# A change to a kernel

A Trainium2 kernel in Tile for eight cores. Each change is traced through the code before it is run; then its result is given, and at the end why.

## The inputs

From the reference program:

~~~python
kernel_name = 'mk_adj_resnorm_d4_adj_r2_50ebd6'
~~~

The reference program's inputs, by name, type and shape, before any split over the cores:

~~~text
x: bfloat16 [2048, 256]
adj: bfloat16 [2048, 2048]
L0_gnn_t: bfloat16 [1]
L0_gnn_weight: bfloat16 [256, 256]
L2_gnn_Wq: bfloat16 [256, 2048]
L2_gnn_Wk: bfloat16 [256, 2048]
L2_gnn_Wv: bfloat16 [256, 2048]
L2_gnn_Wout: bfloat16 [2048, 256]
L3_gnn_weight: bfloat16 [256, 256]
L3_gnn_bias: bfloat16 [256]
~~~

## The kernel

This version passes the check below.

~~~python
import numpy as np
import ml_dtypes
import concourse.bass as bass
import concourse.tile as tile
from concourse import mybir
BF = mybir.dt.bfloat16
F32 = mybir.dt.float32
ALU = mybir.AluOpType
ACTF = mybir.ActivationFunctionType
GROUPS = [list(range(8))]
EPS = 1e-5
def input_shard_spec():
    return {"L2_gnn_Wout": (("core_a", "core_b", "hbm"), None)}
def kernel(tc, ins, outs):
    nc = tc.nc
    out = outs[0]
    ident_np = np.eye(128, dtype=np.float32).astype(ml_dtypes.bfloat16)
    sel_np = np.zeros((128, 2, 4, 128), np.float32)
    for p in range(128):
        for b in range(2):
            for j in range(4):
                sel_np[p, b, j, 64 * b + 4 * (p % 16) + j] = 1.0
    sel_np = sel_np.reshape(128, 1024).astype(ml_dtypes.bfloat16)
    ident_d = nc.inline_tensor(ident_np, name="ident_c")
    sel_d = nc.inline_tensor(sel_np, name="sel_c")
    def dep(later, earlier):
        tc.add_manual_dep(later.ins, earlier.ins.name,
                          mybir.DependencyInfo(mybir.DependencyClass.Sync, mybir.DependencyReason.DATA),
                          reason="dma order")
    with tc.sbuf_pool(name="sb", bufs=1) as sb, tc.sbuf_pool(name="wk", bufs=3) as wk, \
            tc.psum_pool(name="ps", bufs=1) as ps:
        def T(shape, name, dt=BF, tag=None):
            return sb.tile(shape, dt, name=name, tag=tag or name)
        def bank(tag, dt=F32, bufs=1):
            return ps.tile([128, 512] if dt == F32 else [128, 1024], dt, name=f"bank_{tag}", tag=tag, bufs=bufs)
        pid = nc.sync.partition_id()
        ident = T([128, 128], "ident")
        adjR = T([128, 2, 2048], "adjR", tag="r3")
        xs = T([128, 2, 8, 256], "xs", tag="r0")
        xo = T([128, 2, 256], "xo")
        W0 = T([128, 2, 256], "W0")
        W3 = T([128, 2, 256], "W3")
        tt = T([128, 1], "tt")
        Wq = T([128, 2, 2048], "Wq")
        Wk = T([128, 2, 2048], "Wk")
        Wv = T([128, 2, 2048], "Wv", tag="r4")
        Wo = T([128, 2, 256], "Wo")
        sel = T([128, 2, 4, 128], "sel")
        biasb = T([128, 256], "biasb")
        adj = ins["adj"]
        x = ins["x"]
        xv = x[:, :].rearrange("(rh p c) d -> p rh c d", rh=2, c=8)
        nc.scalar.dma_start(out=ident[:], in_=ident_d[:, :])
        nc.scalar.dma_start(out=xs[:, 0], in_=xv[:, 0])
        aown = adj[bass.ds(pid * 256, 256), :].rearrange("(t p) m -> t p m", t=2)
        for nt in range(2):
            nc.sync.dma_start(out=adjR[:, nt, :], in_=aown[nt])
        nc.sync.dma_start(out=xs[:, 1], in_=xv[:, 1])
        xown = x[bass.ds(pid * 256, 256), :].rearrange("(t p) m -> t p m", t=2)
        for nt in range(2):
            nc.sync.dma_start(out=xo[:, nt, :], in_=xown[nt])
        nc.scalar.dma_start(out=W0[:], in_=ins["L0_gnn_weight"][:, :].rearrange("(k p) e -> p k e", p=128))
        nc.scalar.dma_start(out=tt[:], in_=ins["L0_gnn_t"][None, :].to_broadcast([128, 1]))
        nc.sync.dma_start(out=Wv[:], in_=ins["L2_gnn_Wv"][:, :].rearrange("(k p) e -> p k e", p=128))
        nc.sync.dma_start(out=Wo[:], in_=ins["L2_gnn_Wout"][:, :].rearrange("(k p) e -> p k e", p=128))
        nc.sync.dma_start(out=Wk[:], in_=ins["L2_gnn_Wk"][:, :].rearrange("(k p) e -> p k e", p=128))
        wq_dma = nc.sync.dma_start(out=Wq[:], in_=ins["L2_gnn_Wq"][:, :].rearrange("(k p) e -> p k e", p=128))
        x1s = T([128, 2, 258], "x1s")
        x1g = T([128, 8, 2, 258], "x1g", tag="rx")
        ETo = T([128, 4, 16, 64], "ETo", tag="r5")
        ETg = [T([128, 8, 16, 64], f"ETg{q}") for q in range(4)]
        part = [T([128, 4, 256], f"part{q}", tag=f"part{q % 2}") for q in range(4)]
        recv = [T([128, 4, 256], f"recv{q}") for q in range(4)]
        x3s = T([128, 2, 256], "x3s")
        x3g = [T([128, 8, 256], f"x3g{t}") for t in range(2)]
        ys = T([128, 2, 256], "ys")
        yg = [T([128, 8, 256], f"yg{t}") for t in range(2)]
        wz = T([128, 512], "wz")
        nc.vector.memset(wz[:], 0.0)
        pw = bank("M")
        for _ in range(9):
            nc.tensor.matmul(pw[:], lhsT=wz[:, 0:128], rhs=wz[:], start=True, stop=True)
        mhalf = T([128, 2], "mhalf", F32)
        nc.gpsimd.memset(mhalf[:], -0.5)
        nc.gpsimd.memset(x1s[:, :, 256:257], 1.0)
        nc.gpsimd.memset(x1s[:, :, 257:258], 0.0)
        ttf = T([128, 1], "ttf", F32)
        omt = T([128, 1], "omt", F32)
        def vec_copy(o, i):
            nc.vector.tensor_copy(o, i)
        def act_copy(o, i):
            nc.scalar.copy(o, i)
        def layernorm(v, o, lo=0, hi=128):
            st = wk.tile([128, 6], F32, name="ln_st")
            mv = wk.tile([128, 2], F32, name="ln_mv")
            rstd = wk.tile([128, 1], F32, name="ln_rstd")
            nc.vector.bn_stats(st[lo:hi], v)
            nc.vector.bn_aggr(mv[lo:hi], st[lo:hi])
            nc.vector.tensor_scalar(rstd[lo:hi], mv[lo:hi, 1:2], EPS, None, ALU.add)
            nc.gpsimd.tensor_tensor(rstd[lo:hi], rstd[lo:hi], mhalf[lo:hi, 0:1], ALU.pow)
            return nc.vector.tensor_scalar(o, v, mv[lo:hi, 0:1], rstd[lo:hi], ALU.subtract, ALU.mult)
        shared = [x1g[:]] + [e[:] for e in ETg] + [r[:] for r in recv] + [g[:] for g in x3g] + [g[:] for g in yg]
        with tc.collective(replica_groups=GROUPS, shared_outs=shared, sems=15) as cc:
            sem = list(cc.sems)
            def gather(dst, src, pat):
                s = sem.pop(0)
                r = cc.remote_dma_broadcast_einops(dst, src, remote_sem=s, repeat=pat)
                cc.wait_inc(s, 16, acquire=[dst])
                return cc.last_trigger
            adjT = T([128, 16, 256], "adjT", tag="rA")
            for k4 in range(4):
                pt = bank("A", BF, 3)
                for kk in range(4):
                    kt = k4 * 4 + kk
                    rh, c = kt // 8, kt % 8
                    for nt in range(2):
                        st = 1024 * rh + c
                        nc.tensor.transpose(pt[:, kk * 256 + nt * 128: kk * 256 + nt * 128 + 128],
                                            adjR[:, nt, st: st + 1017: 8], ident[:])
                (vec_copy if k4 % 2 else act_copy)(adjT[:, k4 * 4:k4 * 4 + 4, :], pt[:].rearrange("p (k n) -> p k n", k=4))
            nc.vector.tensor_copy(ttf[:], tt[:])
            nc.vector.tensor_scalar(omt[:], ttf[:], -1.0, 1.0, ALU.mult, ALU.add)
            xoT = T([128, 2, 256], "xoT", F32)
            pt = bank("A", BF, 3)
            for dt in range(2):
                for nt in range(2):
                    nc.tensor.transpose(pt[:, dt * 256 + nt * 128: dt * 256 + nt * 128 + 128],
                                        xo[:, nt, dt * 128:dt * 128 + 128], ident[:])
            nc.scalar.activation(xoT[:], pt[:, 0:512].rearrange("p (a b) -> p a b", a=2), ACTF.Copy, scale=omt[:])
            zT = T([128, 2, 256], "zT")
            pz = [bank(f"O{dt}") for dt in range(2)]
            for kt in range(16):
                for dt in range(2):
                    nc.tensor.matmul(pz[dt][:, 0:256], lhsT=xs[:, kt // 8, kt % 8, dt * 128:dt * 128 + 128],
                                     rhs=adjT[:, kt, :], start=(kt == 0), stop=(kt == 15))
            for dt in range(2):
                nc.vector.scalar_tensor_tensor(zT[:, dt, :], pz[dt][:, 0:256], ttf[:], xoT[:, dt, :], ALU.mult, ALU.add)
            ln1 = None
            for nt in range(2):
                py = bank(f"O{2 + nt}")
                for dt in range(2):
                    nc.tensor.matmul(py[:, 0:256], lhsT=zT[:, dt, nt * 128:nt * 128 + 128], rhs=W0[:, dt, :],
                                     start=(dt == 0), stop=(dt == 1))
                v = wk.tile([128, 256], F32, name="v")
                nc.vector.tensor_add(v[:], py[:, 0:256], xo[:, nt, :])
                ln1 = layernorm(v[:], x1s[:, nt, 0:256])
            gather(x1g[:], x1s[:], "R p t f -> S p R t f")
            dep(wq_dma, ln1)
            cnt = T([128, 2], "cnt", F32)
            rcnt = T([128, 2], "rcnt", F32)
            inc = T([128, 2, 2048], "inc", tag="r2")
            for nt in range(2):
                nc.vector.tensor_scalar(inc[:, nt, :], adjR[:, nt, :], 0.0, 0.0, ALU.is_gt, ALU.add,
                                        accum_out=cnt[:, nt:nt + 1])
                nc.vector.tensor_scalar(rcnt[:, nt:nt + 1], cnt[:, nt:nt + 1], 1e-24, None, ALU.max)
                nc.gpsimd.tensor_tensor(rcnt[:, nt:nt + 1], rcnt[:, nt:nt + 1], mhalf[:, 0:1], ALU.pow)
                nc.vector.tensor_scalar(inc[:, nt, :], inc[:, nt, :], rcnt[:, nt:nt + 1], None, ALU.mult)
                nc.vector.tensor_tensor(inc[:, nt, :], inc[:, nt, :], adjR[:, nt, :], ALU.add)
            incT = T([128, 16, 256], "incT", tag="r3")
            for k4 in range(4):
                pt = bank("A", BF, 3)
                for kk in range(4):
                    kt = k4 * 4 + kk
                    for nt in range(2):
                        nc.tensor.transpose(pt[:, kk * 256 + nt * 128: kk * 256 + nt * 128 + 128],
                                            inc[:, nt, kt * 128:kt * 128 + 128], ident[:])
                (vec_copy if k4 % 2 else act_copy)(incT[:, k4 * 4:k4 * 4 + 4, :], pt[:].rearrange("p (k n) -> p k n", k=4))
            gat = []
            for q in range(4):
                a = adjT[:, :, 64 * q:64 * q + 64]
                eT = wk.tile([128, 16, 64], BF, name="eT", bufs=2)
                eq = wk.tile([128, 16, 64], BF, name="eq", bufs=2)
                nc.scalar.activation(eT[:], a, ACTF.Exp, scale=2.0)
                nc.vector.tensor_scalar(eq[:], a, 0.0, None, ALU.is_equal)
                nc.vector.tensor_tensor(ETo[:, q], eT[:], eq[:], ALU.subtract)
                gat.append(gather(ETg[q][:], ETo[:, q], "R p k i -> S p R k i"))
            adjC = T([128, 8, 2, 256], "adjC", tag="rA")
            late = []
            acol = adj[:, bass.ds(pid * 256, 256)].rearrange("(r t p) j -> t p r j", t=2, p=128)
            for nt in range(2):
                late.append(nc.sync.dma_start(out=adjC[:, :, nt, :], in_=acol[nt]))
            late.append(nc.sync.dma_start(out=sel[:], in_=sel_d[:, :].rearrange("p (b j m) -> p b j m", b=2, j=4)))
            late.append(nc.sync.dma_start(out=W3[:], in_=ins["L3_gnn_weight"][:, :].rearrange("(k p) e -> p k e", p=128)))
            late.append(nc.sync.dma_start(out=biasb[:], in_=ins["L3_gnn_bias"][None, :].to_broadcast([128, 256])))
            for d in late:
                dep(d, gat[0])
            WvT = T([128, 8, 2, 256], "WvT", tag="r0")
            for c2 in range(4):
                pt = bank("A", BF, 3)
                for cc_ in range(2):
                    c = 2 * c2 + cc_
                    for dpt in range(2):
                        for dt in range(2):
                            o = cc_ * 512 + dpt * 256 + dt * 128
                            nc.tensor.transpose(pt[:, o:o + 128],
                                                Wv[:, dt, c * 256 + dpt * 128:c * 256 + dpt * 128 + 128], ident[:])
                (vec_copy if c2 % 2 else act_copy)(WvT[:, 2 * c2:2 * c2 + 2], pt[:].rearrange("p (c a b) -> p c a b", c=2, a=2))
            Wvo = T([128, 2, 8, 256], "Wvo", tag="r4")
            for c2 in range(4):
                for dt in range(2):
                    pw = bank(f"O{2 + dt}")
                    for cc_ in range(2):
                        c = 2 * c2 + cc_
                        for dpt in range(2):
                            nc.tensor.matmul(pw[:, cc_ * 256:cc_ * 256 + 256], lhsT=WvT[:, c, dpt, dt * 128:dt * 128 + 128],
                                             rhs=Wo[:, dpt, :], start=(dpt == 0), stop=(dpt == 1))
                    (vec_copy if dt % 2 else act_copy)(Wvo[:, dt, 2 * c2:2 * c2 + 2, :], pw[:].rearrange("p (c e) -> p c e", c=2))
            x2o = T([128, 2, 256], "x2o")
            rdeg = T([128, 2], "rdeg", F32)
            for nt in range(2):
                p1 = bank(f"O{nt}")
                for kt in range(16):
                    nc.tensor.matmul(p1[:, 0:257], lhsT=incT[:, kt, nt * 128:nt * 128 + 128],
                                     rhs=x1g[:, kt // 2, kt % 2, 0:257], start=(kt == 0), stop=(kt == 15))
                nc.vector.reciprocal(rdeg[:, nt:nt + 1], p1[:, 256:257])
                v = wk.tile([128, 256], F32, name="v")
                nc.vector.scalar_tensor_tensor(v[:], p1[:, 0:256], rdeg[:, nt:nt + 1], x1s[:, nt, 0:256],
                                               ALU.mult, ALU.add)
                layernorm(v[:], x2o[:, nt, :])
            x2T = T([128, 2, 256], "x2T")
            x2Tq = T([128, 2, 256], "x2Tq")
            pt = bank("A", BF, 3)
            for nt in range(2):
                for dt in range(2):
                    nc.tensor.transpose(pt[:, dt * 256 + nt * 128:dt * 256 + nt * 128 + 128],
                                        x2o[:, nt, dt * 128:dt * 128 + 128], ident[:])
            vec_copy(x2T[:], pt[:, 0:512].rearrange("p (a b) -> p a b", a=2))
            for dt in range(2):
                act_copy(x2Tq[:, dt, :].rearrange("p (q r i) -> p r q i", q=4, r=8),
                         pt[:, dt * 256:dt * 256 + 256].rearrange("p (r q i) -> p r q i", q=4, r=8))
            KT = T([128, 2, 8, 256], "KT", tag="r0")
            QT = T([128, 2, 2048], "QT", tag="r2")
            Vp = T([128, 2, 8, 257], "Vp", tag="rx")
            nc.gpsimd.memset(Vp[:, :, :, 256:257], 1.0)
            def proj_t(W, dst, c2, dpt, ev):
                pk = bank("A", F32, 3)
                for cc_ in range(2):
                    c = 2 * c2 + cc_
                    for dt in range(2):
                        nc.tensor.matmul(pk[:, cc_ * 256:cc_ * 256 + 256],
                                         lhsT=W[:, dt, c * 256 + dpt * 128:c * 256 + dpt * 128 + 128],
                                         rhs=x2T[:, dt, :], start=(dt == 0), stop=(dt == 1))
                ev(dst[:, dpt, 2 * c2:2 * c2 + 2, :], pk[:].rearrange("p (c r) -> p c r", c=2))
            def proj_q(q, dpt, ev):
                pk = bank("A", F32, 3)
                for c in range(8):
                    for dt in range(2):
                        nc.tensor.matmul(pk[:, c * 64:c * 64 + 64],
                                         lhsT=Wq[:, dt, c * 256 + dpt * 128:c * 256 + dpt * 128 + 128],
                                         rhs=x2Tq[:, dt, q * 64:q * 64 + 64], start=(dt == 0), stop=(dt == 1))
                ev(QT[:, dpt, q * 512:q * 512 + 512].rearrange("p (x c) -> p c x", c=8),
                   pk[:].rearrange("p (c x) -> p c x", c=8))
            def proj_v(c2, rh, ev):
                pk = bank("A", F32, 3)
                for dt in range(2):
                    nc.tensor.matmul(pk[:], lhsT=x2T[:, dt, rh * 128:rh * 128 + 128],
                                     rhs=Wvo[:, dt, 2 * c2:2 * c2 + 2, :], start=(dt == 0), stop=(dt == 1))
                ev(Vp[:, rh, 2 * c2:2 * c2 + 2, 0:256], pk[:].rearrange("p (c e) -> p c e", c=2))
            x3o = T([128, 2, 256], "x3o")
            g0 = T([128, 2, 256], "g0", F32)
            GT = T([128, 2, 256], "GT")
            dis = T([128, 2], "dis", F32)
            def degrees():
                pd = bank("M")
                for jt in range(2):
                    for kt in range(16):
                        nc.tensor.matmul(pd[:, jt:jt + 1], lhsT=adjC[:, kt // 2, kt % 2, jt * 128:jt * 128 + 128],
                                         rhs=x1s[:, 0, 256:257], start=(kt == 0), stop=(kt == 15))
                nc.vector.tensor_copy(dis[:], pd[:, 0:2])
                nc.gpsimd.tensor_tensor(dis[:], dis[:], mhalf[:], ALU.pow)
            def tail(q):
                b, nt = q % 2, q // 2
                lo, hi = 64 * b, 64 * b + 64
                pm = bank("M")
                for j in range(4):
                    nc.tensor.matmul(pm[:, 0:256], lhsT=sel[:, b, j, :], rhs=recv[q][:, j, :], start=(j == 0), stop=(j == 3))
                v = wk.tile([128, 256], F32, name="v")
                nc.vector.tensor_add(v[lo:hi], pm[lo:hi, 0:256], x2o[lo:hi, nt, :])
                layernorm(v[lo:hi], x3o[lo:hi, nt, :], lo, hi)
                nc.vector.tensor_scalar(x3s[lo:hi, nt, :], x3o[lo:hi, nt, :], dis[lo:hi, nt:nt + 1], None, ALU.mult)
                gather(x3g[nt][lo:hi], x3s[lo:hi, nt, :], "R p d -> S p R d")
            def aggregate(nt):
                pg = bank("M")
                for dt in range(2):
                    for r in range(8):
                        nc.tensor.matmul(pg[:, dt * 256:dt * 256 + 256], lhsT=x3g[nt][:, r, dt * 128:dt * 128 + 128],
                                         rhs=adjC[:, r, nt, :], start=(r == 0), stop=(r == 7))
                if nt == 0:
                    nc.vector.tensor_copy(g0[:], pg[:].rearrange("p (a b) -> p a b", a=2))
                else:
                    nc.vector.tensor_add(GT[:], pg[:].rearrange("p (a b) -> p a b", a=2), g0[:])
            def score(q, kt):
                rh, c = kt
                S = bank("A", F32, 3)
                for dpt in range(2):
                    nc.tensor.matmul(S[:], lhsT=KT[:, dpt, c, rh * 128:rh * 128 + 128],
                                     rhs=QT[:, dpt, q * 512:q * 512 + 512], start=(dpt == 0), stop=(dpt == 1))
                ex = wk.tile([128, 512], BF, name="ex")
                P = wk.tile([128, 512], BF, name="P", bufs=4)
                nc.scalar.activation(ex[:], S[:], ACTF.Exp, scale=1.0 / 16.0)
                nc.vector.tensor_tensor(P[:].rearrange("p (r i) -> p r i", r=8), ex[:].rearrange("p (r i) -> p r i", r=8),
                                        ETg[q][:, :, rh * 8 + c, :], ALU.mult)
                return P
            Ob = {}
            def pv(q, n, kt, P):
                rh, c = kt
                if n == 0:
                    Ob[q] = [bank(f"O{j}") for j in range(4)]
                for j in range(4):
                    nc.tensor.matmul(Ob[q][j][:, 0:257], lhsT=P[:, j::4], rhs=Vp[:, rh, c, :],
                                     start=(n == 0), stop=(n == 15))
                if n < 15:
                    return
                rs = wk.tile([128, 4], F32, name="rs")
                for j in range(4):
                    nc.vector.reciprocal(rs[:, j:j + 1], Ob[q][j][:, 256:257])
                    if j % 2:
                        nc.vector.tensor_scalar(part[q][:, j, :], Ob[q][j][:, 0:256], rs[:, j:j + 1], None, ALU.mult)
                    else:
                        nc.scalar.activation(part[q][:, j, :], Ob[q][j][:, 0:256], ACTF.Copy, scale=rs[:, j:j + 1])
                s = sem.pop(0)
                cc.remote_dma_broadcast_einops(recv[q][:], part[q][:], remote_sem=s, rearrange="R (S i) j d -> S (R i) j d")
                cc.wait_inc(s, 16, acquire=[recv[q][:]])
            order = [(rh, 2 * c2 + cc_) for c2 in range(4) for rh in range(2) for cc_ in range(2)]
            for dpt in range(2):
                proj_t(Wk, KT, 0, dpt, act_copy if dpt else vec_copy)
            for dpt in range(2):
                proj_q(0, dpt, act_copy if dpt else vec_copy)
            for rh in range(2):
                proj_v(0, rh, act_copy if rh else vec_copy)
            pend = []
            for q in range(4):
                for n, kt in enumerate(order):
                    if q == 0 and n % 4 == 1 and n // 4 < 3:
                        for dpt in range(2):
                            proj_t(Wk, KT, n // 4 + 1, dpt, act_copy if dpt else vec_copy)
                    if q == 0 and n % 4 == 3 and n // 4 < 3:
                        for rh in range(2):
                            proj_v(n // 4 + 1, rh, act_copy if rh else vec_copy)
                    if q < 3 and n in (12, 14):
                        proj_q(q + 1, (n - 12) // 2, vec_copy)
                    if q == 0 and n == 10:
                        degrees()
                    pend.append((q, n, kt, score(q, kt)))
                    if len(pend) > 2:
                        pv(*pend.pop(0))
                    if q >= 1 and n == 6:
                        tail(q - 1)
                    if q == 2 and n == 12:
                        aggregate(0)
            for a in pend:
                pv(*a)
            tail(3)
            aggregate(1)
            xb = T([128, 2, 256], "xb", F32)
            for jt in range(2):
                py = bank(f"O{jt}")
                for dt in range(2):
                    nc.tensor.matmul(py[:, 0:256], lhsT=GT[:, dt, jt * 128:jt * 128 + 128], rhs=W3[:, dt, :], start=(dt == 0), stop=(dt == 1))
                nc.vector.tensor_add(xb[:, jt, :], x3o[:, jt, :], biasb[:])
                v = wk.tile([128, 256], F32, name="v")
                nc.vector.scalar_tensor_tensor(v[:], py[:, 0:256], dis[:, jt:jt + 1], xb[:, jt, :], ALU.mult, ALU.add)
                layernorm(v[:], ys[:, jt, :])
                gather(yg[jt][:], ys[:, jt, :], "R p d -> S p R d")
                ov = out[:, :].rearrange("(r t p) d -> p r t d", t=2, p=128)
                nc.sync.dma_start(out=ov[:, :, jt, :], in_=yg[jt][:])
~~~

## The check

Each version is built for the chip and then run in the instruction-level simulator with its race detector on. The run must end, and the outputs must be finite and agree with the reference within bounds. A version can fail by a data race, a semaphore race, a deadlock, NaN or inf, wrong values, a read of memory that it has not written, or a refusal by the build. The simulator fills memory that was never written with NaN and refuses most reads of bytes that still belong to an earlier tile. Tile gives a tile its slot at its first write; tiles of one tag take their slots in the order in which the code first writes them, while other ready work may be reordered; a deadlock over slots is found when the kernel is built.

## Change 1, to the kernel above

~~~diff
--- before.py
+++ after.py
@@ -9,6 +9,8 @@
 ACTF = mybir.ActivationFunctionType
 GROUPS = [list(range(8))]
 EPS = 1e-5
+ORD = [(rh, 2 * c2 + cc_) for c2 in range(4) for rh in range(2) for cc_ in range(2)]
+ESHIFT = 40.0
 def input_shard_spec():
     return {"L2_gnn_Wout": (("core_a", "core_b", "hbm"), None)}
 def kernel(tc, ins, outs):
@@ -53,24 +55,26 @@
         nc.scalar.dma_start(out=ident[:], in_=ident_d[:, :])
         nc.scalar.dma_start(out=xs[:, 0], in_=xv[:, 0])
         aown = adj[bass.ds(pid * 256, 256), :].rearrange("(t p) m -> t p m", t=2)
+        xown = x[bass.ds(pid * 256, 256), :].rearrange("(t p) m -> t p m", t=2)
         for nt in range(2):
             nc.sync.dma_start(out=adjR[:, nt, :], in_=aown[nt])
         nc.sync.dma_start(out=xs[:, 1], in_=xv[:, 1])
-        xown = x[bass.ds(pid * 256, 256), :].rearrange("(t p) m -> t p m", t=2)
         for nt in range(2):
             nc.sync.dma_start(out=xo[:, nt, :], in_=xown[nt])
         nc.scalar.dma_start(out=W0[:], in_=ins["L0_gnn_weight"][:, :].rearrange("(k p) e -> p k e", p=128))
         nc.scalar.dma_start(out=tt[:], in_=ins["L0_gnn_t"][None, :].to_broadcast([128, 1]))
+        nc.sync.dma_start(out=Wo[:], in_=ins["L2_gnn_Wout"][:, :].rearrange("(k p) e -> p k e", p=128))
         nc.sync.dma_start(out=Wv[:], in_=ins["L2_gnn_Wv"][:, :].rearrange("(k p) e -> p k e", p=128))
-        nc.sync.dma_start(out=Wo[:], in_=ins["L2_gnn_Wout"][:, :].rearrange("(k p) e -> p k e", p=128))
-        nc.sync.dma_start(out=Wk[:], in_=ins["L2_gnn_Wk"][:, :].rearrange("(k p) e -> p k e", p=128))
-        wq_dma = nc.sync.dma_start(out=Wq[:], in_=ins["L2_gnn_Wq"][:, :].rearrange("(k p) e -> p k e", p=128))
+        wkv = ins["L2_gnn_Wk"][:, :].rearrange("(k p) e -> p k e", p=128)
+        late1 = [nc.sync.dma_start(out=Wk[:, :, 0:512], in_=wkv[:, :, 0:512]),
+                 nc.sync.dma_start(out=Wq[:], in_=ins["L2_gnn_Wq"][:, :].rearrange("(k p) e -> p k e", p=128)),
+                 nc.sync.dma_start(out=Wk[:, :, 512:2048], in_=wkv[:, :, 512:2048])]
         x1s = T([128, 2, 258], "x1s")
-        x1g = T([128, 8, 2, 258], "x1g", tag="rx")
+        x1g = [T([128, 8, 258], f"x1g{t}", tag=f"rx{t}") for t in range(2)]
         ETo = T([128, 4, 16, 64], "ETo", tag="r5")
         ETg = [T([128, 8, 16, 64], f"ETg{q}") for q in range(4)]
-        part = [T([128, 4, 256], f"part{q}", tag=f"part{q % 2}") for q in range(4)]
-        recv = [T([128, 4, 256], f"recv{q}") for q in range(4)]
+        recvA = T([128, 3, 4, 256], "recvA")
+        recvB = T([128, 4, 256], "recvB")
         x3s = T([128, 2, 256], "x3s")
         x3g = [T([128, 8, 256], f"x3g{t}") for t in range(2)]
         ys = T([128, 2, 256], "ys")
@@ -81,7 +85,11 @@
         for _ in range(9):
             nc.tensor.matmul(pw[:], lhsT=wz[:, 0:128], rhs=wz[:], start=True, stop=True)
         mhalf = T([128, 2], "mhalf", F32)
+        esh = T([128, 1], "esh", F32)
+        ones = T([128, 1], "ones")
         nc.gpsimd.memset(mhalf[:], -0.5)
+        nc.gpsimd.memset(esh[:], ESHIFT)
+        nc.gpsimd.memset(ones[:], 1.0)
         nc.gpsimd.memset(x1s[:, :, 256:257], 1.0)
         nc.gpsimd.memset(x1s[:, :, 257:258], 0.0)
         ttf = T([128, 1], "ttf", F32)
@@ -90,7 +98,7 @@
             nc.vector.tensor_copy(o, i)
         def act_copy(o, i):
             nc.scalar.copy(o, i)
-        def layernorm(v, o, lo=0, hi=128):
+        def stats(v, lo=0, hi=128):
             st = wk.tile([128, 6], F32, name="ln_st")
             mv = wk.tile([128, 2], F32, name="ln_mv")
             rstd = wk.tile([128, 1], F32, name="ln_rstd")
@@ -98,8 +106,10 @@
             nc.vector.bn_aggr(mv[lo:hi], st[lo:hi])
             nc.vector.tensor_scalar(rstd[lo:hi], mv[lo:hi, 1:2], EPS, None, ALU.add)
             nc.gpsimd.tensor_tensor(rstd[lo:hi], rstd[lo:hi], mhalf[lo:hi, 0:1], ALU.pow)
-            return nc.vector.tensor_scalar(o, v, mv[lo:hi, 0:1], rstd[lo:hi], ALU.subtract, ALU.mult)
-        shared = [x1g[:]] + [e[:] for e in ETg] + [r[:] for r in recv] + [g[:] for g in x3g] + [g[:] for g in yg]
+            return mv[lo:hi, 0:1], rstd[lo:hi]
+        def norm(o, v, m, r):
+            return nc.vector.tensor_scalar(o, v, m, r, ALU.subtract, ALU.mult)
+        shared = [g[:] for g in x1g] + [e[:] for e in ETg] + [recvA[:], recvB[:]] + [g[:] for g in x3g] + [g[:] for g in yg]
         with tc.collective(replica_groups=GROUPS, shared_outs=shared, sems=15) as cc:
             sem = list(cc.sems)
             def gather(dst, src, pat):
@@ -107,83 +117,107 @@
                 r = cc.remote_dma_broadcast_einops(dst, src, remote_sem=s, repeat=pat)
                 cc.wait_inc(s, 16, acquire=[dst])
                 return cc.last_trigger
+            def exchange(dst, src):
+                s = sem.pop(0)
+                cc.remote_dma_broadcast_einops(dst, src, remote_sem=s, rearrange="R (S i) j d -> S (R i) j d")
+                cc.wait_inc(s, 16, acquire=[dst])
             adjT = T([128, 16, 256], "adjT", tag="rA")
-            for k4 in range(4):
-                pt = bank("A", BF, 3)
-                for kk in range(4):
-                    kt = k4 * 4 + kk
-                    rh, c = kt // 8, kt % 8
-                    for nt in range(2):
+            adjTv = adjT[:].rearrange("p (a r b) n -> p r a b n", a=4, r=2)
+            cnt = T([128, 2], "cnt", F32)
+            rcnt = T([128, 2], "rcnt", F32)
+            inc = T([128, 2, 2048], "inc", tag="r2")
+            for nt in range(2):
+                for rh in range(2):
+                    pt = bank("A", BF, 3)
+                    for c in range(8):
                         st = 1024 * rh + c
-                        nc.tensor.transpose(pt[:, kk * 256 + nt * 128: kk * 256 + nt * 128 + 128],
-                                            adjR[:, nt, st: st + 1017: 8], ident[:])
-                (vec_copy if k4 % 2 else act_copy)(adjT[:, k4 * 4:k4 * 4 + 4, :], pt[:].rearrange("p (k n) -> p k n", k=4))
+                        nc.tensor.transpose(pt[:, c * 128:c * 128 + 128], adjR[:, nt, st: st + 1017: 8], ident[:])
+                    (vec_copy if nt and rh else act_copy)(adjTv[:, rh, :, :, nt * 128:nt * 128 + 128],
+                                                   pt[:].rearrange("p (a b n) -> p a b n", a=4, b=2))
+            for nt in range(2):
+                nc.vector.tensor_scalar(inc[:, nt, :], adjR[:, nt, :], 0.0, 0.0, ALU.is_gt, ALU.add,
+                                        accum_out=cnt[:, nt:nt + 1])
+                nc.vector.tensor_scalar(rcnt[:, nt:nt + 1], cnt[:, nt:nt + 1], 1e-24, None, ALU.max)
+                nc.gpsimd.tensor_tensor(rcnt[:, nt:nt + 1], rcnt[:, nt:nt + 1], mhalf[:, 0:1], ALU.pow)
+                nc.vector.tensor_scalar(inc[:, nt, :], inc[:, nt, :], rcnt[:, nt:nt + 1], None, ALU.mult)
+                for h in range(2):
+                    sl = slice(1024 * h, 1024 * h + 1024)
+                    (nc.gpsimd if (nt == 0 and h == 0) else nc.vector).tensor_tensor(inc[:, nt, sl], inc[:, nt, sl], adjR[:, nt, sl], ALU.add)
             nc.vector.tensor_copy(ttf[:], tt[:])
             nc.vector.tensor_scalar(omt[:], ttf[:], -1.0, 1.0, ALU.mult, ALU.add)
             xoT = T([128, 2, 256], "xoT", F32)
-            pt = bank("A", BF, 3)
+            pt = bank("M", BF)
             for dt in range(2):
                 for nt in range(2):
                     nc.tensor.transpose(pt[:, dt * 256 + nt * 128: dt * 256 + nt * 128 + 128],
                                         xo[:, nt, dt * 128:dt * 128 + 128], ident[:])
             nc.scalar.activation(xoT[:], pt[:, 0:512].rearrange("p (a b) -> p a b", a=2), ACTF.Copy, scale=omt[:])
             zT = T([128, 2, 256], "zT")
-            pz = [bank(f"O{dt}") for dt in range(2)]
-            for kt in range(16):
-                for dt in range(2):
-                    nc.tensor.matmul(pz[dt][:, 0:256], lhsT=xs[:, kt // 8, kt % 8, dt * 128:dt * 128 + 128],
-                                     rhs=adjT[:, kt, :], start=(kt == 0), stop=(kt == 15))
-            for dt in range(2):
-                nc.vector.scalar_tensor_tensor(zT[:, dt, :], pz[dt][:, 0:256], ttf[:], xoT[:, dt, :], ALU.mult, ALU.add)
-            ln1 = None
-            for nt in range(2):
-                py = bank(f"O{2 + nt}")
-                for dt in range(2):
-                    nc.tensor.matmul(py[:, 0:256], lhsT=zT[:, dt, nt * 128:nt * 128 + 128], rhs=W0[:, dt, :],
-                                     start=(dt == 0), stop=(dt == 1))
-                v = wk.tile([128, 256], F32, name="v")
-                nc.vector.tensor_add(v[:], py[:, 0:256], xo[:, nt, :])
-                ln1 = layernorm(v[:], x1s[:, nt, 0:256])
-            gather(x1g[:], x1s[:], "R p t f -> S p R t f")
-            dep(wq_dma, ln1)
-            cnt = T([128, 2], "cnt", F32)
-            rcnt = T([128, 2], "rcnt", F32)
-            inc = T([128, 2, 2048], "inc", tag="r2")
-            for nt in range(2):
-                nc.vector.tensor_scalar(inc[:, nt, :], adjR[:, nt, :], 0.0, 0.0, ALU.is_gt, ALU.add,
-                                        accum_out=cnt[:, nt:nt + 1])
-                nc.vector.tensor_scalar(rcnt[:, nt:nt + 1], cnt[:, nt:nt + 1], 1e-24, None, ALU.max)
-                nc.gpsimd.tensor_tensor(rcnt[:, nt:nt + 1], rcnt[:, nt:nt + 1], mhalf[:, 0:1], ALU.pow)
-                nc.vector.tensor_scalar(inc[:, nt, :], inc[:, nt, :], rcnt[:, nt:nt + 1], None, ALU.mult)
-                nc.vector.tensor_tensor(inc[:, nt, :], inc[:, nt, :], adjR[:, nt, :], ALU.add)
+            pz = [bank(f"O{i}") for i in range(4)]
+            for rh in range(2):
+                for nt in range(2):
+                    for c in range(8):
+                        n = ORD.index((rh, c))
+                        for dt in range(2):
+                            nc.tensor.matmul(pz[2 * nt + dt][:, 0:128], lhsT=xs[:, rh, c, dt * 128:dt * 128 + 128],
+                                             rhs=adjT[:, n, nt * 128:nt * 128 + 128], start=(rh == 0 and c == 0),
+                                             stop=(rh == 1 and c == 7))
+            for nt in range(2):
+                sl = slice(nt * 128, nt * 128 + 128)
+                for dt in range(2):
+                    nc.vector.scalar_tensor_tensor(zT[:, dt, sl], pz[2 * nt + dt][:, 0:128], ttf[:], xoT[:, dt, sl], ALU.mult, ALU.add)
+                py = bank("A", F32, 3)
+                nc.tensor.matmul(py[:, 0:256], lhsT=ident[:], rhs=xo[:, nt, :], start=True, stop=False)
+                for dt in range(2):
+                    nc.tensor.matmul(py[:, 0:256], lhsT=zT[:, dt, sl], rhs=W0[:, dt, :], start=False, stop=(dt == 1))
+                m, r = stats(py[:, 0:256])
+                ln1 = norm(x1s[:, nt, 0:256], py[:, 0:256], m, r)
+                gather(x1g[nt][:], x1s[:, nt, :], "R p f -> S p R f")
+            for d in late1:
+                dep(d, ln1)
             incT = T([128, 16, 256], "incT", tag="r3")
-            for k4 in range(4):
-                pt = bank("A", BF, 3)
-                for kk in range(4):
-                    kt = k4 * 4 + kk
-                    for nt in range(2):
-                        nc.tensor.transpose(pt[:, kk * 256 + nt * 128: kk * 256 + nt * 128 + 128],
-                                            inc[:, nt, kt * 128:kt * 128 + 128], ident[:])
-                (vec_copy if k4 % 2 else act_copy)(incT[:, k4 * 4:k4 * 4 + 4, :], pt[:].rearrange("p (k n) -> p k n", k=4))
+            for nt in range(2):
+                for h in range(2):
+                    pt = bank("A", BF, 3)
+                    for kk in range(8):
+                        kt = h * 8 + kk
+                        nc.tensor.transpose(pt[:, kk * 128:kk * 128 + 128], inc[:, nt, kt * 128:kt * 128 + 128], ident[:])
+                    act_copy(incT[:, h * 8:h * 8 + 8, nt * 128:nt * 128 + 128], pt[:].rearrange("p (k n) -> p k n", k=8))
             gat = []
-            for q in range(4):
+            def expo(q):
                 a = adjT[:, :, 64 * q:64 * q + 64]
                 eT = wk.tile([128, 16, 64], BF, name="eT", bufs=2)
                 eq = wk.tile([128, 16, 64], BF, name="eq", bufs=2)
-                nc.scalar.activation(eT[:], a, ACTF.Exp, scale=2.0)
-                nc.vector.tensor_scalar(eq[:], a, 0.0, None, ALU.is_equal)
-                nc.vector.tensor_tensor(ETo[:, q], eT[:], eq[:], ALU.subtract)
-                gat.append(gather(ETg[q][:], ETo[:, q], "R p k i -> S p R k i"))
-            adjC = T([128, 8, 2, 256], "adjC", tag="rA")
-            late = []
-            acol = adj[:, bass.ds(pid * 256, 256)].rearrange("(r t p) j -> t p r j", t=2, p=128)
-            for nt in range(2):
-                late.append(nc.sync.dma_start(out=adjC[:, :, nt, :], in_=acol[nt]))
-            late.append(nc.sync.dma_start(out=sel[:], in_=sel_d[:, :].rearrange("p (b j m) -> p b j m", b=2, j=4)))
-            late.append(nc.sync.dma_start(out=W3[:], in_=ins["L3_gnn_weight"][:, :].rearrange("(k p) e -> p k e", p=128)))
-            late.append(nc.sync.dma_start(out=biasb[:], in_=ins["L3_gnn_bias"][None, :].to_broadcast([128, 256])))
-            for d in late:
-                dep(d, gat[0])
+                nc.scalar.activation(eT[:], a, ACTF.Exp, scale=2.0, bias=esh[:])
+                nc.vector.tensor_scalar(eq[:], a, 0.0, None, ALU.not_equal)
+                nc.vector.tensor_tensor(ETo[:, q], eT[:], eq[:], ALU.mult)
+                for lo, hi in ([(0, 4), (4, 16)] if q == 0 else [(0, 16)]):
+                    gat.append(gather(ETg[q][:, :, lo:hi, :], ETo[:, q, lo:hi, :], "R p k i -> S p R k i"))
+            expo(0)
+            x2o = T([128, 2, 256], "x2o")
+            x2T = T([128, 2, 256], "x2T")
+            x2Tq = T([128, 2, 256], "x2Tq")
+            rdeg = T([128, 2], "rdeg", F32)
+            p1 = [bank(f"O{nt}") for nt in range(2)]
+            for kn in range(2):
+                for nt in range(2):
+                    for R in range(8):
+                        nc.tensor.matmul(p1[nt][:, 0:257], lhsT=incT[:, 2 * R + kn, nt * 128:nt * 128 + 128],
+                                         rhs=x1g[kn][:, R, 0:257], start=(kn == 0 and R == 0), stop=(kn == 1 and R == 7))
+            for nt in range(2):
+                nc.vector.reciprocal(rdeg[:, nt:nt + 1], p1[nt][:, 256:257])
+                v = wk.tile([128, 256], F32, name="v")
+                nc.vector.scalar_tensor_tensor(v[:], p1[nt][:, 0:256], rdeg[:, nt:nt + 1], x1s[:, nt, 0:256],
+                                               ALU.mult, ALU.add)
+                m, r = stats(v[:])
+                norm(x2o[:, nt, :], v[:], m, r)
+                pt = bank("A", BF, 3)
+                for dt in range(2):
+                    nc.tensor.transpose(pt[:, dt * 128:dt * 128 + 128], x2o[:, nt, dt * 128:dt * 128 + 128], ident[:])
+                vec_copy(x2T[:, :, nt * 128:nt * 128 + 128], pt[:, 0:256].rearrange("p (a b) -> p a b", a=2))
+                for dt in range(2):
+                    act_copy(x2Tq[:, dt, :].rearrange("p (q r i) -> p r q i", q=4, r=8)[:, 4 * nt:4 * nt + 4],
+                             pt[:, dt * 128:dt * 128 + 128].rearrange("p (r q i) -> p r q i", q=4, r=4))
             WvT = T([128, 8, 2, 256], "WvT", tag="r0")
             for c2 in range(4):
                 pt = bank("A", BF, 3)
@@ -205,33 +239,23 @@
                             nc.tensor.matmul(pw[:, cc_ * 256:cc_ * 256 + 256], lhsT=WvT[:, c, dpt, dt * 128:dt * 128 + 128],
                                              rhs=Wo[:, dpt, :], start=(dpt == 0), stop=(dpt == 1))
                     (vec_copy if dt % 2 else act_copy)(Wvo[:, dt, 2 * c2:2 * c2 + 2, :], pw[:].rearrange("p (c e) -> p c e", c=2))
-            x2o = T([128, 2, 256], "x2o")
-            rdeg = T([128, 2], "rdeg", F32)
-            for nt in range(2):
-                p1 = bank(f"O{nt}")
-                for kt in range(16):
-                    nc.tensor.matmul(p1[:, 0:257], lhsT=incT[:, kt, nt * 128:nt * 128 + 128],
-                                     rhs=x1g[:, kt // 2, kt % 2, 0:257], start=(kt == 0), stop=(kt == 15))
-                nc.vector.reciprocal(rdeg[:, nt:nt + 1], p1[:, 256:257])
-                v = wk.tile([128, 256], F32, name="v")
-                nc.vector.scalar_tensor_tensor(v[:], p1[:, 0:256], rdeg[:, nt:nt + 1], x1s[:, nt, 0:256],
-                                               ALU.mult, ALU.add)
-                layernorm(v[:], x2o[:, nt, :])
-            x2T = T([128, 2, 256], "x2T")
-            x2Tq = T([128, 2, 256], "x2Tq")
-            pt = bank("A", BF, 3)
-            for nt in range(2):
-                for dt in range(2):
-                    nc.tensor.transpose(pt[:, dt * 256 + nt * 128:dt * 256 + nt * 128 + 128],
-                                        x2o[:, nt, dt * 128:dt * 128 + 128], ident[:])
-            vec_copy(x2T[:], pt[:, 0:512].rearrange("p (a b) -> p a b", a=2))
-            for dt in range(2):
-                act_copy(x2Tq[:, dt, :].rearrange("p (q r i) -> p r q i", q=4, r=8),
-                         pt[:, dt * 256:dt * 256 + 256].rearrange("p (r q i) -> p r q i", q=4, r=8))
+            for q in range(1, 4):
+                expo(q)
+            adjC = T([128, 8, 2, 256], "adjC", tag="rA")
+            late = []
+            acol = adj[:, bass.ds(pid * 256, 256)].rearrange("(r t p) j -> t p r j", t=2, p=128)
+            for nt in range(2):
+                late.append(nc.sync.dma_start(out=adjC[:, :, nt, :], in_=acol[nt]))
+            late.append(nc.sync.dma_start(out=sel[:], in_=sel_d[:, :].rearrange("p (b j m) -> p b j m", b=2, j=4)))
+            late.append(nc.sync.dma_start(out=W3[:], in_=ins["L3_gnn_weight"][:, :].rearrange("(k p) e -> p k e", p=128)))
+            late.append(nc.sync.dma_start(out=biasb[:], in_=ins["L3_gnn_bias"][None, :].to_broadcast([128, 256])))
+            for d in late:
+                dep(d, gat[-1])
             KT = T([128, 2, 8, 256], "KT", tag="r0")
             QT = T([128, 2, 2048], "QT", tag="r2")
-            Vp = T([128, 2, 8, 257], "Vp", tag="rx")
-            nc.gpsimd.memset(Vp[:, :, :, 256:257], 1.0)
+            Vp = [T([128, 8, 257], f"Vp{rh}", tag=f"rx{rh}") for rh in range(2)]
+            for rh in range(2):
+                nc.gpsimd.memset(Vp[rh][:, :, 256:257], 1.0)
             def proj_t(W, dst, c2, dpt, ev):
                 pk = bank("A", F32, 3)
                 for cc_ in range(2):
@@ -255,9 +279,11 @@
                 for dt in range(2):
                     nc.tensor.matmul(pk[:], lhsT=x2T[:, dt, rh * 128:rh * 128 + 128],
                                      rhs=Wvo[:, dt, 2 * c2:2 * c2 + 2, :], start=(dt == 0), stop=(dt == 1))
-                ev(Vp[:, rh, 2 * c2:2 * c2 + 2, 0:256], pk[:].rearrange("p (c e) -> p c e", c=2))
+                ev(Vp[rh][:, 2 * c2:2 * c2 + 2, 0:256], pk[:].rearrange("p (c e) -> p c e", c=2))
+            partA = None
+            partB = T([128, 4, 256], "partB")
             x3o = T([128, 2, 256], "x3o")
-            g0 = T([128, 2, 256], "g0", F32)
+            xb = T([128, 2, 256], "xb", F32)
             GT = T([128, 2, 256], "GT")
             dis = T([128, 2], "dis", F32)
             def degrees():
@@ -265,32 +291,28 @@
                 for jt in range(2):
                     for kt in range(16):
                         nc.tensor.matmul(pd[:, jt:jt + 1], lhsT=adjC[:, kt // 2, kt % 2, jt * 128:jt * 128 + 128],
-                                         rhs=x1s[:, 0, 256:257], start=(kt == 0), stop=(kt == 15))
+                                         rhs=ones[:], start=(kt == 0), stop=(kt == 15))
                 nc.vector.tensor_copy(dis[:], pd[:, 0:2])
                 nc.gpsimd.tensor_tensor(dis[:], dis[:], mhalf[:], ALU.pow)
-            def tail(q):
-                b, nt = q % 2, q // 2
-                lo, hi = 64 * b, 64 * b + 64
+            def tail(qs):
+                nt = qs[0] // 2
+                lo, hi = 64 * (qs[0] % 2), 64 * (qs[-1] % 2) + 64
                 pm = bank("M")
-                for j in range(4):
-                    nc.tensor.matmul(pm[:, 0:256], lhsT=sel[:, b, j, :], rhs=recv[q][:, j, :], start=(j == 0), stop=(j == 3))
-                v = wk.tile([128, 256], F32, name="v")
-                nc.vector.tensor_add(v[lo:hi], pm[lo:hi, 0:256], x2o[lo:hi, nt, :])
-                layernorm(v[lo:hi], x3o[lo:hi, nt, :], lo, hi)
-                nc.vector.tensor_scalar(x3s[lo:hi, nt, :], x3o[lo:hi, nt, :], dis[lo:hi, nt:nt + 1], None, ALU.mult)
+                nc.tensor.matmul(pm[:, 0:256], lhsT=ident[:], rhs=x2o[:, nt, :], start=True, stop=False)
+                for q in qs:
+                    for j in range(4):
+                        rv = recvB[:, j, :] if q == 3 else recvA[:, q, j, :]
+                        nc.tensor.matmul(pm[:, 0:256], lhsT=sel[:, q % 2, j, :], rhs=rv, start=False, stop=(q == qs[-1] and j == 3))
+                v = pm[lo:hi, 0:256]
+                m, r = stats(v, lo, hi)
+                rd = wk.tile([128, 1], F32, name="rd")
+                nc.vector.tensor_tensor(rd[lo:hi], r, dis[lo:hi, nt:nt + 1], ALU.mult)
+                norm(x3s[lo:hi, nt, :], v, m, rd[lo:hi])
                 gather(x3g[nt][lo:hi], x3s[lo:hi, nt, :], "R p d -> S p R d")
-            def aggregate(nt):
-                pg = bank("M")
-                for dt in range(2):
-                    for r in range(8):
-                        nc.tensor.matmul(pg[:, dt * 256:dt * 256 + 256], lhsT=x3g[nt][:, r, dt * 128:dt * 128 + 128],
-                                         rhs=adjC[:, r, nt, :], start=(r == 0), stop=(r == 7))
-                if nt == 0:
-                    nc.vector.tensor_copy(g0[:], pg[:].rearrange("p (a b) -> p a b", a=2))
-                else:
-                    nc.vector.tensor_add(GT[:], pg[:].rearrange("p (a b) -> p a b", a=2), g0[:])
-            def score(q, kt):
-                rh, c = kt
+                norm(x3o[lo:hi, nt, :], v, m, r)
+                nc.gpsimd.tensor_tensor(xb[lo:hi, nt, :], x3o[lo:hi, nt, :], biasb[lo:hi], ALU.add)
+            def score(q, n):
+                rh, c = ORD[n]
                 S = bank("A", F32, 3)
                 for dpt in range(2):
                     nc.tensor.matmul(S[:], lhsT=KT[:, dpt, c, rh * 128:rh * 128 + 128],
@@ -299,29 +321,35 @@
                 P = wk.tile([128, 512], BF, name="P", bufs=4)
                 nc.scalar.activation(ex[:], S[:], ACTF.Exp, scale=1.0 / 16.0)
                 nc.vector.tensor_tensor(P[:].rearrange("p (r i) -> p r i", r=8), ex[:].rearrange("p (r i) -> p r i", r=8),
-                                        ETg[q][:, :, rh * 8 + c, :], ALU.mult)
+                                        ETg[q][:, :, n, :], ALU.mult)
                 return P
             Ob = {}
-            def pv(q, n, kt, P):
-                rh, c = kt
+            rsum = T([128, 4, 4], "rsum", F32)
+            def pv1(q, n, P, j):
+                rh, c = ORD[n]
+                nc.tensor.matmul(Ob[q][j][:, 0:257], lhsT=P[:, j::4], rhs=Vp[rh][:, c, :], start=(n == 0), stop=(n == 15))
+            def pv(q, n, P):
                 if n == 0:
                     Ob[q] = [bank(f"O{j}") for j in range(4)]
                 for j in range(4):
-                    nc.tensor.matmul(Ob[q][j][:, 0:257], lhsT=P[:, j::4], rhs=Vp[:, rh, c, :],
-                                     start=(n == 0), stop=(n == 15))
-                if n < 15:
-                    return
-                rs = wk.tile([128, 4], F32, name="rs")
-                for j in range(4):
-                    nc.vector.reciprocal(rs[:, j:j + 1], Ob[q][j][:, 256:257])
-                    if j % 2:
-                        nc.vector.tensor_scalar(part[q][:, j, :], Ob[q][j][:, 0:256], rs[:, j:j + 1], None, ALU.mult)
-                    else:
-                        nc.scalar.activation(part[q][:, j, :], Ob[q][j][:, 0:256], ACTF.Copy, scale=rs[:, j:j + 1])
-                s = sem.pop(0)
-                cc.remote_dma_broadcast_einops(recv[q][:], part[q][:], remote_sem=s, rearrange="R (S i) j d -> S (R i) j d")
-                cc.wait_inc(s, 16, acquire=[recv[q][:]])
-            order = [(rh, 2 * c2 + cc_) for c2 in range(4) for rh in range(2) for cc_ in range(2)]
+                    pv1(q, n, P, j)
+                if n == 15:
+                    for j in range(4):
+                        normalise(q, j)
+            def normalise(q, j):
+                rs = wk.tile([128, 1], F32, name="rs", bufs=4)
+                nc.vector.tensor_copy(rsum[:, q, j:j + 1], Ob[q][j][:, 256:257])
+                nc.vector.reciprocal(rs[:], Ob[q][j][:, 256:257])
+                o = partB[:, j, :] if q == 3 else partA[:, q, j, :]
+                if j % 2:
+                    nc.vector.tensor_scalar(o, Ob[q][j][:, 0:256], rs[:], None, ALU.mult)
+                else:
+                    nc.scalar.activation(o, Ob[q][j][:, 0:256], ACTF.Copy, scale=rs[:])
+            def agg(pg, nt, lo, hi, first, last):
+                for dt in range(2):
+                    for r in range(8):
+                        nc.tensor.matmul(pg[dt][:, 0:256], lhsT=x3g[nt][lo:hi, r, dt * 128:dt * 128 + 128],
+                                         rhs=adjC[lo:hi, r, nt, :], start=(first and r == 0), stop=(last and r == 7))
             for dpt in range(2):
                 proj_t(Wk, KT, 0, dpt, act_copy if dpt else vec_copy)
             for dpt in range(2):
@@ -330,37 +358,50 @@
                 proj_v(0, rh, act_copy if rh else vec_copy)
             pend = []
             for q in range(4):
-                for n, kt in enumerate(order):
+                for n in range(16):
                     if q == 0 and n % 4 == 1 and n // 4 < 3:
                         for dpt in range(2):
                             proj_t(Wk, KT, n // 4 + 1, dpt, act_copy if dpt else vec_copy)
                     if q == 0 and n % 4 == 3 and n // 4 < 3:
                         for rh in range(2):
                             proj_v(n // 4 + 1, rh, act_copy if rh else vec_copy)
+                    if q == 0 and n == 15:
+                        partA = T([128, 3, 4, 256], "partA", tag="r4")
                     if q < 3 and n in (12, 14):
                         proj_q(q + 1, (n - 12) // 2, vec_copy)
                     if q == 0 and n == 10:
                         degrees()
-                    pend.append((q, n, kt, score(q, kt)))
+                    pend.append((q, n, score(q, n)))
+                    if q == 3 and n >= 14:
+                        continue
                     if len(pend) > 2:
                         pv(*pend.pop(0))
-                    if q >= 1 and n == 6:
-                        tail(q - 1)
-                    if q == 2 and n == 12:
-                        aggregate(0)
-            for a in pend:
-                pv(*a)
-            tail(3)
-            aggregate(1)
-            xb = T([128, 2, 256], "xb", F32)
+                    if q == 3 and n == 2:
+                        exchange(recvA[:].rearrange("p q j d -> p (q j) d"), partA[:].rearrange("p q j d -> p (q j) d"))
+                    if q == 3 and n == 7:
+                        tail([0, 1])
+                    if q == 3 and n == 10:
+                        tail([2])
+            for j in range(4):
+                for a in pend:
+                    pv1(*a, j)
+                normalise(3, j)
+            exchange(recvB[:], partB[:])
+            pg = [bank(f"A", F32, 3) for i in range(2)]
+            agg(pg, 0, 0, 128, True, False)
+            tail([3])
+            agg(pg, 1, 0, 64, False, False)
+            agg(pg, 1, 64, 128, False, True)
+            for dt in range(2):
+                (act_copy if dt else vec_copy)(GT[:, dt, :], pg[dt][:, 0:256])
+            ov = out[:, :].rearrange("(r t p) d -> p r t d", t=2, p=128)
             for jt in range(2):
                 py = bank(f"O{jt}")
                 for dt in range(2):
                     nc.tensor.matmul(py[:, 0:256], lhsT=GT[:, dt, jt * 128:jt * 128 + 128], rhs=W3[:, dt, :], start=(dt == 0), stop=(dt == 1))
-                nc.vector.tensor_add(xb[:, jt, :], x3o[:, jt, :], biasb[:])
                 v = wk.tile([128, 256], F32, name="v")
                 nc.vector.scalar_tensor_tensor(v[:], py[:, 0:256], dis[:, jt:jt + 1], xb[:, jt, :], ALU.mult, ALU.add)
-                layernorm(v[:], ys[:, jt, :])
+                m, r = stats(v[:])
+                norm(ys[:, jt, :], v[:], m, r)
                 gather(yg[jt][:], ys[:, jt, :], "R p d -> S p R d")
-                ov = out[:, :].rearrange("(r t p) d -> p r t d", t=2, p=128)
                 nc.sync.dma_start(out=ov[:, :, jt, :], in_=yg[jt][:])
~~~

### Trace

1. The hunks in order.
 - `ORD` and `ESHIFT` are new.
 - The loads of Wo, Wv, Wk and Wq are reordered. Wk is split at column 512, and three DMAs sit in `late1`.
 - `x1g` becomes two tiles (tags rx0, rx1); `part`/`recv` become recvA, recvB, partA (tag r4) and partB.
 - `esh` and `ones` are added, and layernorm is split into `stats` and `norm`.
 - adjT is stored in ORD order. `inc` moves up, with one gpsimd add.
 - pz uses banks O0..O3, xoT uses M, and py uses A with an identity matmul.
 - Two x1 gathers replace one. expo(0) has two gathers, and expo(1..3) come later with a bias and a `not_equal` mask.
 - The p1 loop is interleaved, x2T is copied per half, and Vp is two tiles.
 - tail takes a list and reads PSUM directly. `agg` replaces `aggregate`, with partition ranges. The last four P tiles are drained per j, and the ending is rewritten.

2. adjT order. `"p (a r b) n -> p r a b n"` with a=4, r=2 gives slot 4a+2r+b. For (rh,c)=(1,5), a=2 and b=1, so the slot is 11; ORD.index((1,5)) is 4·2+2+1 = 11. The first pair (0,0) gives 0 and the last (1,7) gives 15. pz reads `adjT[:, n, ...]` by that index, and score reads `ETg[q][:, :, n, :]` with (rh,c)=ORD[n]. The orders agree.

3. Semaphores. The x1 gathers pop 2 and expo pops 2+1+1+1, making 7. recvA makes 8, tail([0,1]) 9, tail([2]) 10, recvB 11, tail([3]) 12, and the two yg gathers 14. Fifteen were asked for and each is used at most once, so no wait shares one.

4. Loads. Does score or proj read Wk early? proj_t with c2=0 reads columns 0..511, written by the first Wk DMA; later c2 read the second. `late1` waits on ln1 of nt=1, which needs adjR, xs, xo, W0 and tt, none of them in late1. No cycle.

5. x1 and p1. `x1s[:, nt, :]` is covered by norm (0:256) and the two memsets (256, 257). x1g[kn][:,R] pairs with incT[2R+kn], the old kt//2, kt%2 pairing. p1[0] and p1[1] are different banks, each with one start and one stop. Vp0 and Vp1 (4112 bytes) replace x1g tiles (4128) in rx0 and rx1 after those matmuls. incT (r3) follows the last adjR reads, since both inc passes come first. Closed.

6. Exponent shift. The factor e^40 is about 2.4e17. It multiplies numerator and row sum alike, and column 256 of Vp carries the sum; bf16 has fp32's exponent range. The old value at a=0 was 1−1=0, and the mask also gives 0. bias `esh[:]` is [128,1] F32, written by memset. Unless scores are very large, the reciprocal stays in normal range.

7. x2Tq halves. The source index is r·32+q·8+i with r of 4, written to `[:, 4 * nt:4 * nt + 4]`. For nt=1, r becomes 4..7. Correct.

8. partA and pend. Is partA None at its first use? It is assigned at q=0, n=15. (0,15) is popped at q=1, n=1, and the closure then reads the assigned name. Tag r4 goes Wv, Wvo, partA; Wvo's last read is proj_v(3) at n=11, and 6 KiB fits in the 8 KiB slot. At q=3, n=1 pops (2,15), and the exchange at n=2 finds q=0..2 complete. At q=3, n=13 pops (3,11); pend then ends as 12, 13, 14, 15, which is four P tiles in `bufs=4`. pv1 starts nothing anew and stops at n=15. Closed.

9. tail. The identity matmul has start=True, and the sel matmuls follow with the stop on the last q, j=3. For [2] only rows 0:64 are read, and rows 64:128 are ignored. bn_stats and norm have one PSUM tensor input each. The gpsimd add touches x3o, biasb and xb, all in SBUF. `rd`, `rstd` and `dis` share lo:hi. M is single-buffered and each pm is released after its norms. recvA is acquired by the exchange at n=2, before tail at n=7. Closed.

10. New rsum. It is written by tensor_copy and never read, so it is harmless. `ones` is set before degrees.

11. agg. pg[0] and pg[1] are two A banks. The first call covers partitions 0..127 with start at r=0. Then come `agg(pg, 1, 0, 64, False, False)` and `agg(pg, 1, 64, 128, False, True)`. Numerically the sum over 64+64 rows is the old sum, and x3g[1][0:64] and [64:128] are each acquired by their own tail.

12. Where do these matmuls sit in the array? `lhsT=x3g[nt][lo:hi, ...]` starts at partition 0 and then at 64, with K=64. The Trainium skill's TensorE page takes the row tile from the operands' start partition, so these are row tiles 0 and 64, in disjoint row groups that can run concurrently. Both write all 128 partitions of the same bank pg[dt], columns 0:256. The PSUM page says different row tiles may not access one PSUM bank at the same time, that software must synchronise them, and that such writes raise PSUM_COLLISION at four or more columns.

13. Does anything order them? The order is pg[0] rows 0:64 (8 matmuls), pg[1] rows 0:64 (8), pg[0] rows 64:128 (8), pg[1] rows 64:128 (8). Between two TensorE instructions Tile leaves only queue order, which it states is enough except across row tiles, and the advised form is a PSUM tile per row tile. The upper half also waits for tail([3])'s gather. That gather descends from pm matmuls issued before the lower half, so it does not follow the completion of the lower half's writes. No semaphore links the two.

14. Softening facts: eight matmuls separate same-bank writes, and the TensorE page measures matmuls starting and ending in program order. An actual overlap in one cycle is therefore unlikely in timing, but the ordering is not synchronised, and a detector that follows row tiles would report it. Whether it does so cannot be settled from the lines.

15. The final stage: GT is copied from both pg banks, py uses O0/O1 after normalise, and xb is filled by all three tails. Space does not grow: part loses two 2 KiB tags and g0 goes, against partB.

16. Weighing. Indexing, slots, semaphores and operand rules close. The one exposed place is step 12, two row tiles accumulating into one PSUM bank with no wait between them. The forecast is a PSUM conflict reported as a race, with a pass the main alternative if queue order is accepted.

Verdict before the run: it fails with a data race (chance of passing: 48 in 100).

### Result

The version failed with a data race.

~~~text
concourse.bass_interp.WorkerRaceCondition: Worker process crashed during simulation: 1 (exit code 1), 2 (exit code 1), 3 (exit code 1), 4 (exit code 1), 5 (exit code 1), 6 (exit code 1), 7 (exit code 1), 8 (exit code 1)
Worker 1 raised bass_rust.PsumBankConflict: PSUM bank conflict (core 0): PE WRITE(bank_A_1683) and the earlier PE WRITE(bank_A_1683) both use PSUM bank 2, partitions 0-31, and nothing orders them: the earlier instruction is PE instruction #1780 and engine PE is only synchronized with PE instructions through #1770. PSUM collision: two Tensor Engine matmuls from different row tiles (stationary operands at SBUF partitions 0 and 64, tiling mode 64x128) write the same PSUM bank quadrant (partitions 0-127 and 0-127) without ordering. The PE array runs different row tiles of one tiling mode concurren [cut]
Prior Instruction I-1735 :  PE Matmult out=[dt.float32@bank_A_1683_set:[[512, 128], [1, 256]]] in=[dt.bfloat16@adjC_572_set+3840:[[4096, 64], [1, 256]], dt.bfloat16@x3g1_144_set+1920:[[2048, 64], [1, 128]]] start_tensor_calc=False stop_tensor_calc=False tile_size=(64, 128) tile_position=(0, 0) ldweights=False  layer=timed_kernel
Current Instruction I-1744 :  PE Matmult out=[dt.float32@bank_A_1683_set:[[512, 128], [1, 256]]] in=[dt.bfloat16@adjC_572_set+262400:[[4096, 64], [1, 256]], dt.bfloat16@x3g1_144_set+131200:[[2048, 64], [1, 128]]] start_tensor_calc=False stop_tensor_calc=False tile_size=(64, 128) tile_position=(64, 0) ldweights=False  layer=timed_kernel
Prior Instruction Traceback:
File "kernel.py", line 393, in kernel
agg(pg, 1, 0, 64, False, False)
File "kernel.py", line 351, in agg
nc.tensor.matmul(pg[dt][:, 0:256], lhsT=x3g[nt][lo:hi, r, dt * 128:dt * 128 + 128],
~~~

## Trying a fix

Steps 12 and 13 found this: I-1735 is `agg(pg, 1, 0, 64, False, False)` at dt=1, r=7; I-1744 is the upper call's dt=1, r=0. Both write bank 2 from row tiles 0 and 64. Separate banks, summed afterwards, keep the early lower half.

~~~diff
--- before.py
+++ after.py
@@ -391,8 +391,12 @@
             agg(pg, 0, 0, 128, True, False)
             tail([3])
-            agg(pg, 1, 0, 64, False, False)
-            agg(pg, 1, 64, 128, False, True)
+            agg(pg, 1, 0, 64, False, True)
+            g0 = T([128, 2, 256], "g0", F32)
             for dt in range(2):
-                (act_copy if dt else vec_copy)(GT[:, dt, :], pg[dt][:, 0:256])
+                (act_copy if dt else vec_copy)(g0[:, dt, :], pg[dt][:, 0:256])
+            ph = [bank(f"O{2 + dt}") for dt in range(2)]
+            agg(ph, 1, 64, 128, True, True)
+            for dt in range(2):
+                nc.vector.tensor_add(GT[:, dt, :], ph[dt][:, 0:256], g0[:, dt, :])
             ov = out[:, :].rearrange("(r t p) d -> p r t d", t=2, p=128)
             for jt in range(2):
~~~

Row tile 64 now writes only O2 and O3, free after `normalise(3, j)`, while row tile 0 stays in the A banks. Each group has its own start and stop, and each add has one PSUM input. `g0` takes 2 KiB, less than the change released from part and g0, and eight banks remain. The final output stage has not been seen to run, so a hidden fault there is the main risk. Chance of passing: 85 in 100.

The patched version passed the check.

The run confirms that separate banks for the two row tiles are enough for the check, and that no later fault shows; the patched version was not run on a chip. The message reports the pair at dt=1; the patch separates the row tiles' banks for dt=0 as well and keeps the early lower half. It gives up accumulation of all rows in `pg[dt]`: `g0`, two copies and two adds combine the sums. No other printed matmul contracts a 64-row slice.

## Why change 1 failed

The Trainium skill's PSUM page gives the deciding rule: different row tiles may not access one bank at the same time, and software must order them. Before the change, `aggregate` contracted all 128 partitions in each matmul, so one row tile wrote the bank and queue order was enough.

A real collision of two row tiles' writes, at four or more columns, raises an error on the chip. Yet in code order eight matmuls lie between the reported pair, and the TensorE page measures matmuls completing in program order, so harm there is unclear.

The trace in hindsight. Step 12 decided it, with step 13 supplying the missing order. The result settles step 14's open doubt: the detector does follow row tiles and does not accept queue order between two of one tiling mode that write one PSUM bank quadrant. It also adds what step 13 could not see: PE was synchronized with itself only through #1770, ten short of #1780. Step 13 took the order of the `pm` matmuls from the code order; the scheduler may move them, and the message does not show their place. The patch does not rest on that place, since the two row tiles no longer share a bank.

To carry over. When a change splits a matmul's contraction into partition slices that write one PSUM bank quadrant, in the same or in other columns, check whether the slices become different row tiles of one tiling mode; queue order is not enough between those. Give each row tile its own PSUM bank and add the sums afterwards, make the later row tile wait for the earlier one's writes to complete, or keep every matmul at 128 rows.
